# A change to a kernel

A Trainium2 kernel in Tile for eight cores. Each change is traced through the code before it is run; then its result is given, and at the end why.

## The inputs

From the reference program:

~~~python
kernel_name = 'mk_adaln_d1_jaxref_r8_2c10f5'
~~~

The reference program's inputs, by name, type and shape, before any split over the cores:

~~~text
L0_attn_hidden_states: bfloat16 [16, 256, 128]
L0_attn_Wq: bfloat16 [256, 128]
L0_attn_Wk: bfloat16 [256, 128]
L0_attn_Wv: bfloat16 [128, 128]
L0_attn_Wo: bfloat16 [128, 128]
L0_ffn_Ws: bfloat16 [128, 8]
L0_ffn_bs: bfloat16 [8]
L0_ffn_W1: bfloat16 [8, 128, 512]
L0_ffn_b1: bfloat16 [8, 512]
L0_ffn_W2: bfloat16 [8, 512, 128]
L0_ffn_b2: bfloat16 [8, 128]
L0_c: bfloat16 [16, 128]
L0_wmod: bfloat16 [128, 768]
~~~

## The kernel

This version passes the check below.

~~~python
import math
import ml_dtypes
import numpy as np
import concourse.bass as bass
from concourse import mybir
from concourse.libnrt import PhysicalAddress, get_dma_mask_from_physical, logical_to_physical_core_id
ACTF = mybir.ActivationFunctionType
ALU = mybir.AluOpType
AX = mybir.AxisListType
BF = mybir.dt.bfloat16
F32 = mybir.dt.float32
F16 = mybir.dt.float16
ALL = ("core_a", "core_b", "hbm")
ITERS = 6
NSPLIT = 2
NEARLY = 6
NDVE = 3
QKV1 = 6.0
KQ = "p"
NFILL = 10
CB = -20.0
PTB = 8.0
WTB = -19.0
BIASAT = 5
LATED = (0,)
HBANKS = [0, 1, 2, 3, 4, 5]
EBANKS = [5, 4, 3, 2, 1, 0]
W1B = 0.0
PRIO = 15.0
LAG = 3
USEP = 0
ORDER = (0, 1, 4, 2, 3, 5, 6, 7)
LATE = {"PE": 0.12, "POOL": 1.2, "DVE": 0.1, "ACT": 0.1}
LATEAT = 27.0
WINDOW = {"PE": 0.35, "POOL": 0.4, "DVE": 0.1, "ACT": 0.1}
BOOST0 = 4.0
BOOSTR = -6.0
HOW = {(0, 0): "DDPS", (0, 2): "DDPS", (1, 0): "DDPS", (1, 2): "DDPS"}
def input_shard_spec():
    return {
        "L0_attn_hidden_states": (ALL, None, None),
        "L0_c": (ALL, None),
    }
def _consts():
    p = np.arange(128)
    ident = np.eye(128, dtype=np.float32)
    tri = (p[:, None] <= p[None, :]).astype(np.float32)
    row0 = np.zeros((128, 128), np.float32)
    row0[0] = 1.0
    cb = np.concatenate([ident, tri, row0], axis=1).astype(ml_dtypes.bfloat16)
    tau = p % 16
    onehot = (tau[:, None] == np.arange(16)[None, :]).astype(np.float32)
    even = ((p % 32) < 16).astype(np.float32)
    s = [16.0 ** -(k + 1) for k in range(ITERS + 1)]
    tb = [tau * (s[k + 1] - s[k]) for k in range(ITERS - 1)] + [-tau * s[ITERS - 1]]
    tb = np.stack([tau * s[0], tau * s[1]] + tb[1:], axis=1)
    blk = (p[:, None] // 8 == np.arange(4)[None, :]).astype(np.float32)
    cf = np.concatenate([ident, even[:, None], 1.0 - even[:, None], tb, blk], axis=1).astype(np.float32)
    return cb, cf, onehot.astype(np.float16)
def _order(tasks, banks):
    last_w, readers = {}, {}
    for i, t in enumerate(tasks):
        d = set()
        for k in t["r"]:
            if k in last_w:
                d.add(last_w[k])
        for k in t["w"]:
            if k in last_w:
                d.add(last_w[k])
            d |= readers.get(k, set())
        for k in t["r"]:
            readers.setdefault(k, set()).add(i)
        for k in t["w"]:
            last_w[k] = i
            readers[k] = set()
        d.discard(i)
        t["deps"] = d
    n = len(tasks)
    tail = [0.0] * n
    succ = [[] for _ in range(n)]
    for i, t in enumerate(tasks):
        for j in t["deps"]:
            succ[j].append(i)
    for i in range(n - 1, -1, -1):
        t = tasks[i]
        tail[i] = t["dur"] + t["lat"] + max([tail[j] for j in succ[i]], default=0.0)
    users = {}
    for i, t in enumerate(tasks):
        for b in t["uses"]:
            users.setdefault(b, set()).add(i)
    where = {}
    bank_free = {b: 0.0 for bs in banks.values() for b in bs}
    holder = {}
    free, end, done = {}, {}, set()
    pe, rows = [-1], [0.0] * 4
    left = set(range(n))
    while left:
        cand = []
        for i in left:
            t = tasks[i]
            if any(j not in done for j in t["deps"]):
                continue
            st = max([t["at"], free.get(t["eng"], 0.0)] + [end[j] for j in t["deps"]])
            if t["eng"] == "PE":
                row = t["mode"]
                if row < 0 <= pe[0]:
                    st = max(st, max(rows) + 0.11)
                elif pe[0] < 0 <= row:
                    st = st + 0.11
                if row >= 0:
                    st = max(st, rows[row])
            if t["alloc"]:
                st = max(st, min(bank_free[b] for b in banks[t["alloc"][1]]))
                if st == float("inf"):
                    continue
            cand.append((st, i))
        assert cand, "no task can start"
        first = min(cand)
        eng = tasks[first[1]]["eng"]
        lim = first[0] + (LATE if first[0] > LATEAT else WINDOW).get(eng, 0.0)
        best, i = max(
            (c for c in cand if tasks[c[1]]["eng"] == eng and c[0] <= lim),
            key=lambda c: (tasks[c[1]]["prio"] or tail[c[1]] + tasks[c[1]]["boost"], -c[1]),
        )
        t = tasks[i]
        t["start"] = best
        fin = best + t["dur"]
        free[t["eng"]] = fin
        end[i] = fin + t["lat"]
        if t["eng"] == "PE":
            pe[0] = t["mode"]
            if t["mode"] >= 0:
                rows[t["mode"]] = best + 0.43
        if t["alloc"]:
            name, g = t["alloc"][:2]
            b = min(banks[g], key=lambda z: (bank_free[z], z))
            bank_free[b] = float("inf")
            where[name] = b
            t["bank"] = b
        done.add(i)
        left.discard(i)
        for nm in t["uses"]:
            users[nm].discard(i)
            if not users[nm]:
                b = where[nm]
                bank_free[b] = fin + 0.15
    return sorted(range(n), key=lambda i: (tasks[i]["start"], i))
def kernel(tc, ins, outs):
    nc = tc.nc
    x_in = ins["L0_attn_hidden_states"]
    out = outs[0]
    cb_np, cf_np, oh_np = _consts()
    cb_d = nc.inline_tensor(cb_np, name="cb_table")
    cf_d = nc.inline_tensor(cf_np, name="cf_table")
    oh_d = nc.inline_tensor(oh_np, name="oh_table")
    NF = cf_np.shape[1]
    ET = mybir.EngineType
    from contextlib import ExitStack
    with ExitStack() as ctx:
        sb = ctx.enter_context(tc.tile_pool(name="sb", bufs=1))
        BANKS = {"p": [0, 1, 2, 3, 4, 5], "o": [6, 7], "h": HBANKS, "e": EBANKS}
        bank = [
            ctx.enter_context(tc.tile_pool(name=f"bank{i}", bufs=1, space=bass.MemoryType.PSUM)) for i in range(8)
        ]
        ctx.enter_context(tc.manual_schedule(engines={ET.PE, ET.Activation, ET.DVE, ET.SP, ET.Pool}))
        names = set()
        def tile(shape, dt, name):
            assert name not in names
            names.add(name)
            return sb.tile(shape, dt, name=name)
        x = tile([128, 4, 128], BF, "x")
        cT = tile([128, 2], BF, "cT")
        cb = tile([128, 384], BF, "cb")
        wq = tile([128, 2, 128], BF, "wq")
        wkk = tile([128, 2, 128], BF, "wkk")
        wv = tile([128, 128], BF, "wv")
        wo = tile([128, 128], BF, "wo")
        wmod = tile([128, 768], BF, "wmod")
        cf = tile([128, NF], F32, "cf")
        oh = tile([128, 16], F16, "oh")
        xp = tile([128, 2, 2, 128], BF, "xp")
        ws = tile([128, 8], BF, "ws")
        bs = tile([128, 8], BF, "bs")
        b1 = tile([128, 8, 4], BF, "b1")
        b2 = tile([32, 128], BF, "b2")
        w1 = tile([128, 8, 512], BF, "w1")
        w2 = tile([128, 8, 4, 128], BF, "w2")
        ones = tile([128, 128], BF, "ones")
        neghalf = tile([128, 4], F32, "neghalf")
        vaug = tile([128, 4, 16, 9], BF, "vaug")
        every = tile([128, 2, 8, 256], BF, "every")
        dummy = tile([128, 512], BF, "dummy")
        xv = x_in[:].rearrange("b (i p) d -> p (b i) d", p=128)
        nc.sync.dma_start(out=x[:, 0:2], in_=xv[:, 0:2])
        with nc.allow_non_contiguous_dma(reason="256 elements"):
            nc.sync.dma_start(out=cT[:], in_=ins["L0_c"][:].rearrange("b d -> d b"))
        nc.sync.dma_start(out=cb[:], in_=cb_d[:, :])
        nc.sync.dma_start(out=wkk[:], in_=ins["L0_attn_Wk"][:].rearrange("(p g) i -> p g i", g=2))
        nc.sync.dma_start(out=wq[:], in_=ins["L0_attn_Wq"][:].rearrange("(p g) i -> p g i", g=2))
        nc.sync.dma_start(out=wmod[:], in_=ins["L0_wmod"][:, :])
        nc.sync.dma_start(out=x[:, 2:4], in_=xv[:, 2:4])
        nc.sync.dma_start(out=wv[:], in_=ins["L0_attn_Wv"][:, :])
        nc.gpsimd.dma_start(out=cf[:], in_=cf_d[:, :])
        nc.gpsimd.dma_start(out=wo[:], in_=ins["L0_attn_Wo"][:, :])
        steps = [tile([128, 16], F32, f"steps{k}") for k in range(ITERS)]
        for k in range(ITERS):
            nc.gpsimd.memset(steps[k][:], 16.0 ** -(k + 1))
        nc.vector.memset(ones[:], 1.0)
        nc.vector.memset(dummy[:], 0.0)
        nc.gpsimd.memset(every[:], 0.0)
        nc.vector.memset(neghalf[:], -0.5)
        nc.vector.memset(bs[:], 0.0)
        nc.vector.memset(vaug[:], 1.0)
        nc.sync.dma_start(out=xp[:], in_=x_in[:].rearrange("b (q j) d -> q b j d", j=2))
        nc.sync.dma_start(out=ws[:], in_=ins["L0_ffn_Ws"][:, :])
        nc.sync.dma_start(out=bs[0:1, :], in_=ins["L0_ffn_bs"][:].unsqueeze(0))
        nc.sync.dma_start(out=b1[:], in_=ins["L0_ffn_b1"][:].rearrange("e (p c) -> p e c", c=4))
        for i in range(4):
            nc.sync.dma_start(out=b2[8 * i : 8 * i + 8, :], in_=ins["L0_ffn_b2"][:, :])
        nc.sync.dma_start(out=oh[:], in_=oh_d[:, :])
        for h in range(2):
            nc.sync.dma_start(
                out=w1[:, 4 * h : 4 * h + 4, :],
                in_=ins["L0_ffn_W1"][:].rearrange("e d f -> d e f")[:, 4 * h : 4 * h + 4, :],
            )
            nc.sync.dma_start(
                out=w2[:, 4 * h : 4 * h + 4, :, :],
                in_=ins["L0_ffn_W2"][:].rearrange("e (p c) d -> p e c d", c=4)[:, 4 * h : 4 * h + 4],
            )
        identb = cb[:, 0:128]
        tri = cb[:, 128:256]
        row0 = cb[:, 256:384]
        identf = cf[:, 0:128]
        even = cf[:, 128:129]
        odd = cf[:, 129:130]
        tab = cf[:, 130 : 131 + ITERS]
        blk = cf[0:32, 131 + ITERS : 135 + ITERS]
        tri4 = tri.unsqueeze(1).to_broadcast([128, 4, 128])
        warm = tile([128, 1], F32, "warm")
        nc.scalar.activation(warm[:], ones[:, 0:1], ACTF.Gelu_apprx_tanh)
        hT = tile([128, 512], BF, "hT")
        qT = tile([128, 2, 512], BF, "qT")
        kF = tile([128, 2, 512], BF, "kF")
        kE = tile([128, 2, 512], BF, "kE")
        kO = tile([128, 2, 512], BF, "kO")
        yT = tile([128, 512], BF, "yT")
        x1 = tile([128, 4, 128], F32, "x1")
        h2T = tile([128, 512], BF, "h2T")
        wT = tile([128, 5, 128], BF, "wT")
        wog = tile([128, 2, 128], BF, "wog")
        modc = tile([128, 2, 2, 2], F32, "modc")
        gcol = tile([128, 2], F32, "gcol")
        g = tile([128, 2, 128], F32, "g")
        tasks = []
        P = {}
        base_boost = [0.0]
        def T(eng, dur, fn, r=(), w=(), lat=0.1, alloc=None, uses=(), at=0.0, boost=0.0, mode=-1, prio=None):
            boost = boost + base_boost[0]
            uses = list(uses)
            if alloc:
                uses.append(alloc[0])
            tasks.append(
                dict(
                    eng=eng, dur=dur, fn=fn, r=list(r), w=list(w), lat=lat, alloc=alloc, uses=uses, at=at,
                    boost=boost, mode=mode, prio=prio,
                )
            )
        def PE(fn, cols, **k):
            T("PE", max(cols / 1200.0, 0.027), fn, **k)
        def PEW(fn, cols, **k):
            T("PE", 0.03 + cols / 2400.0, fn, **k)
        def ACT(fn, cols, ap=0, **k):
            T("ACT", 0.05 + cols / 1200.0 + 0.093 * ap, fn, **k)
        def DVE(fn, cols, rate=960.0, fix=0.068, **k):
            T("DVE", fix + cols / rate, fn, **k)
        def POOL(fn, dur, **k):
            T("POOL", dur, fn, **k)
        for key, when in (
            ("x0", 2.65), ("cT", 2.7), ("cb", 3.1), ("wk", 3.3), ("wq", 3.5), ("wmod", 4.1), ("x1in", 4.4), ("wv", 4.6),
            ("cf", 3.6), ("wo", 4.6), ("xp", 6.0), ("ws", 6.0), ("bs", 6.0), ("b1", 6.5), ("b2", 6.5), ("oh", 6.5),
            ("w1a", 9.0), ("w2a", 10.6), ("w1b", 12.2), ("w2b", 13.8),
        ):
            T("dma_" + key, 0.0, None, w=[key], at=when, lat=0.0)
        def layernorm(tag, src, srckeys, b, k, dst, dkey):
            mv = tile([128, 2, 2], F32, f"mv{tag}")
            st = tile([128, 2, 6], F32, f"st{tag}")
            ve = tile([128, 2], F32, f"ve{tag}")
            rs = tile([128, 2], F32, f"rs{tag}")
            xh = tile([128, 2, 128], BF, f"xh{tag}")
            for i in range(2):
                DVE(lambda i=i: nc.vector.bn_stats(st[:, i, :], src[:, i, :]), 128, r=srckeys, w=[f"st{tag}{i}"])
            for i in range(2):
                DVE(lambda i=i: nc.vector.bn_aggr(mv[:, i, :], st[:, i, :]), 7, r=[f"st{tag}{i}"], w=[f"mv{tag}{i}"])
            mvk = [f"mv{tag}0", f"mv{tag}1"]
            DVE(
                lambda: nc.vector.tensor_scalar(ve[:], mv[:, :, 1], 1e-5, None, op0=ALU.add),
                2, r=mvk, w=[f"ve{tag}"],
            )
            POOL(
                lambda: nc.gpsimd.tensor_tensor(rs[:], ve[:], neghalf[:, 0:2], op=ALU.pow),
                0.67, r=[f"ve{tag}"], w=[f"rs{tag}"],
            )
            for i in range(2):
                DVE(
                    lambda i=i: nc.vector.tensor_scalar(
                        xh[:, i, :], src[:, i, :], mv[:, i, 0:1], rs[:, i : i + 1], op0=ALU.subtract, op1=ALU.mult
                    ),
                    128, fix=0.11, r=[f"rs{tag}"] + srckeys, w=[f"xh{tag}{i}"],
                )
            def tr():
                for i in range(2):
                    nc.tensor.transpose(P[f"tp{tag}"][:, i * 128 : (i + 1) * 128], xh[:, i, :], identb)
            PE(tr, 256, r=[f"xh{tag}0", f"xh{tag}1", "cb"], w=[f"tp{tag}"], alloc=(f"tp{tag}", "o", [128, 256], BF))
            ACT(
                lambda: nc.scalar.activation(
                    dst[:, b * 256 : (b + 1) * 256],
                    P[f"tp{tag}"][:],
                    ACTF.Identity,
                    scale=modc[:, k, 1, b : b + 1],
                    bias=modc[:, k, 0, b : b + 1],
                ),
                256, ap=2, r=[f"tp{tag}", "modc"], w=[dkey], uses=[f"tp{tag}"],
            )
        th = tile([128, 2], F32, "th")
        sT = tile([128, 2], BF, "sT")
        ACT(lambda: nc.scalar.activation(th[:], cT[:], ACTF.Tanh, scale=0.5), 2, r=["cT"], w=["th"])
        DVE(
            lambda: nc.vector.scalar_tensor_tensor(
                out=sT[:], in0=th[:], scalar=1.0, in1=cT[:], op0=ALU.add, op1=ALU.mult
            ),
            2, r=["th", "cT"], w=["sT"],
        )
        def wtr():
            for i, src in enumerate((wq[:, 0, :], wq[:, 1, :], wkk[:, 0, :], wkk[:, 1, :])):
                nc.tensor.transpose(P["wps"][:, i, :], src, identb)
        PE(wtr, 512, r=["wq", "wk", "cb"], w=["wps"], alloc=("wps", "p", [128, 4, 128], BF))
        ACT(
            lambda: nc.scalar.copy(
                wT[:, 0:4, :].rearrange("p (m h) c -> p m (h c)", h=2).rearrange("p m (q s) -> p m q s", s=2),
                P["wps"][:].rearrange("p (m s) q -> p m q s", s=2),
            ),
            512, r=["wps"], w=["wT"], uses=["wps"],
        )
        PE(
            lambda: nc.tensor.transpose(P["wvps"][:], wv[:], identb),
            128, r=["wv", "cb"], w=["wvps"], alloc=("wvps", "p", [128, 128], BF),
        )
        ACT(lambda: nc.scalar.copy(wT[:, 4, :], P["wvps"][:]), 128, r=["wvps"], w=["wvT"], uses=["wvps"])
        def modmm():
            for jj, j in enumerate((0, 1, 3, 4, 2)):
                nc.tensor.matmul(
                    P["mod"][:, jj, :], lhsT=wmod[:, j * 128 : (j + 1) * 128], rhs=sT[:], start=True, stop=True
                )
        PE(modmm, 300, r=["wmod", "sT"], w=["mod"], alloc=("mod", "o", [128, 5, 2], F32))
        def modcopy():
            mp = P["mod"][:, 0:4, :].rearrange("p (k s) b -> p k s b", s=2)
            nc.vector.tensor_scalar(modc[:, :, 0, :], mp[:, :, 0, :], 0.5, None, op0=ALU.mult)
            nc.vector.tensor_scalar(modc[:, :, 1, :], mp[:, :, 1, :], 0.5, 1.0, op0=ALU.mult, op1=ALU.add)
        DVE(modcopy, 70, r=["mod"], w=["modc"], uses=["mod"])
        layernorm("a0", x[:, 0:2, :], ["x0"], 0, 0, hT, "hT0")
        layernorm("a1", x[:, 2:4, :], ["x1in"], 1, 0, hT, "hT1")
        gsc = tile([128, 2], F32, "gsc")
        gmc = tile([128, 2], F32, "gmc")
        def gate_cols():
            nc.vector.tensor_scalar(gsc[:], P["mod"][:, 4, :], 0.0, -0.5, op0=ALU.is_ge, op1=ALU.add)
            nc.vector.tensor_tensor(gmc[:], gsc[:], P["mod"][:, 4, :], op=ALU.mult)
            nc.vector.scalar_tensor_tensor(gcol[:], in0=gmc[:], scalar=0.25, in1=gsc[:], op0=ALU.max, op1=ALU.mult)
        DVE(gate_cols, 300, r=["mod"], w=["gcol"], uses=["mod"])
        wg = tile([128, 2, 128], BF, "wg")
        def wgate():
            for b in range(2):
                nc.vector.tensor_scalar(wg[:, b, :], wo[:], gcol[:, b : b + 1], 2.0, op0=ALU.mult, op1=ALU.mult)
        DVE(wgate, 250, r=["gcol", "wo"], w=["wg"], boost=10.0)
        def wgtr():
            for b in range(2):
                nc.tensor.transpose(P["wops"][:, b, :], wg[:, b, :], identb)
        PE(wgtr, 256, r=["wg", "cb"], w=["wops"], boost=10.0, alloc=("wops", "p", [128, 2, 128], BF))
        ACT(lambda: nc.scalar.copy(wog[:], P["wops"][:]), 256, r=["wops"], w=["wog"], boost=10.0, uses=["wops"])
        def grow():
            for b in range(2):
                nc.tensor.matmul(
                    P["g_ps"][:, b, :],
                    lhsT=sT[:, b : b + 1].to_broadcast([128, 128]),
                    rhs=wmod[:, 640:768],
                    start=True,
                    stop=True,
                )
        gsb = tile([128, 2, 128], F32, "gsb")
        gs = tile([128, 2, 128], F32, "gs")
        gm = tile([128, 2, 128], F32, "gm")
        PE(grow, 256, r=["sT", "wmod"], w=["g_ps"], alloc=("g_ps", "p", [128, 2, 128], F32))
        ACT(lambda: nc.scalar.copy(gsb[:], P["g_ps"][:]), 256, r=["g_ps"], w=["gsb"], uses=["g_ps"])
        POOL(
            lambda: nc.gpsimd.tensor_scalar(gs[:], gsb[:], 0.0, -0.5, op0=ALU.is_ge, op1=ALU.add),
            1.03, r=["gsb"], w=["gs"],
        )
        POOL(lambda: nc.gpsimd.tensor_tensor(gm[:], gs[:], gsb[:], op=ALU.mult), 0.7, r=["gs", "gsb"], w=["gm"])
        POOL(
            lambda: nc.gpsimd.tensor_scalar(gm[:], gm[:], 0.25, 2.0, op0=ALU.max, op1=ALU.mult), 1.03, r=[], w=["gm"]
        )
        POOL(lambda: nc.gpsimd.tensor_tensor(g[:], gm[:], gs[:], op=ALU.mult), 0.7, r=["gs", "gm"], w=["g"])
        b1f = tile([128, 8, 4], F32, "b1f")
        POOL(lambda: nc.gpsimd.tensor_copy(b1f[:], b1[:]), 0.15, r=["b1"], w=["b1f"])
        w2g = tile([128, 8 - NEARLY, 2, 4, 128], BF, "w2g")
        def gated_layers(e):
            i = e - NEARLY
            for b in range(2):
                POOL(
                    lambda b=b: nc.gpsimd.tensor_tensor(
                        w2g[:, i, b], w2[:, e], g[:, b, :].unsqueeze(1).to_broadcast([128, 4, 128]), op=ALU.mult
                    ),
                    1.11, r=["w2a" if e < 4 else "w2b", "g"], w=[f"w2g{e}{b}"], boost=-9,
                )
        for e in range(NEARLY, 8):
            gated_layers(e)
        b2g = tile([32, 2, 128], F32, "b2g")
        b2k = tile([32, 4, 128], BF, "b2k")
        POOL(
            lambda: nc.gpsimd.tensor_tensor(
                b2g[:], b2[:].unsqueeze(1).to_broadcast([32, 2, 128]), g[0:32], op=ALU.mult
            ),
            0.62, r=["b2", "g"], w=["b2g"], boost=-30,
        )
        POOL(
            lambda: nc.gpsimd.tensor_tensor(
                b2k[:].rearrange("p (b j) d -> p b j d", j=2), b2g[:].unsqueeze(2).to_broadcast([32, 2, 2, 128]),
                blk.rearrange("p (b j) -> p b j", j=2).unsqueeze(3).to_broadcast([32, 2, 2, 128]), op=ALU.mult,
            ),
            1.1, r=["b2g", "cf"], w=["b2k"], boost=-30,
        )
        UNITS = ((0, 0), (0, 1), (1, 1))
        A = {}
        AVN = {}
        def attention(b):
            cols = slice(b * 256, (b + 1) * 256)
            def kmm():
                for gg in range(2):
                    nc.tensor.matmul(
                        P[f"k{b}"][:, gg, :], lhsT=wT[:, 2 + gg, :], rhs=hT[:, cols], start=True, stop=True
                    )
            def qmm():
                for gg in range(2):
                    nc.tensor.matmul(P[f"q{b}"][:, gg, :], lhsT=wT[:, gg, :], rhs=hT[:, cols], start=True, stop=True)
            mid = base_boost[0]
            base_boost[0] = max(mid, QKV1)
            PE(kmm, 512, r=["wT", f"hT{b}"], w=[f"k{b}"], alloc=(f"k{b}", KQ, [128, 2, 256], F32))
            PE(qmm, 512, r=["wT", f"hT{b}"], w=[f"q{b}"], alloc=(f"q{b}", KQ, [128, 2, 256], F32))
            ACT(lambda: nc.scalar.copy(kF[:, :, cols], P[f"k{b}"][:]), 512, r=[f"k{b}"], w=[f"kF{b}"], uses=[f"k{b}"])
            ACT(
                lambda: nc.scalar.activation(qT[:, :, cols], P[f"q{b}"][:], ACTF.Copy, scale=0.25),
                512, r=[f"q{b}"], w=[f"qT{b}"], uses=[f"q{b}"],
            )
            for nm, kk, col in (("kE", kE, even), ("kO", kO, odd)):
                DVE(
                    lambda kk=kk, col=col: nc.vector.tensor_scalar(
                        kk[:, :, cols], kF[:, :, cols], col, None, op0=ALU.mult
                    ),
                    512, rate=3840.0, fix=0.13, r=[f"kF{b}", "cf"], w=[f"{nm}{b}"],
                )
            def vmm():
                for i in range(2):
                    nc.tensor.matmul(
                        P[f"v{b}"][:, i, :, :].rearrange("p h e -> p (h e)"),
                        lhsT=hT[:, b * 256 + i * 128 : b * 256 + (i + 1) * 128],
                        rhs=wT[:, 4, :],
                        start=True,
                        stop=True,
                    )
            PE(vmm, 256, r=["wvT", f"hT{b}"], w=[f"v{b}"], alloc=(f"v{b}", "o", [128, 2, 16, 8], F32))
            DVE(
                lambda: nc.vector.tensor_copy(vaug[:, 2 * b : 2 * b + 2, :, 0:8], P[f"v{b}"][:]),
                256, r=[f"v{b}"], w=[f"va{b}"], uses=[f"v{b}"],
            )
            base_boost[0] = mid
            def unit(u, r):
                si, ti = UNITS[u]
                key = f"s{b}{u}{r}"
                def smm():
                    for hh in range(4):
                        gg, par = hh // 2, hh % 2
                        nc.tensor.matmul(
                            P[key][:, hh, :],
                            lhsT=(kE, kO)[par][32 * r : 32 * r + 32, gg, b * 256 + si * 128 : b * 256 + (si + 1) * 128],
                            rhs=qT[32 * r : 32 * r + 32, gg, b * 256 + ti * 128 : b * 256 + (ti + 1) * 128],
                            start=True,
                            stop=True,
                        )
                T(
                    "PE", 0.06, smm, r=[f"kE{b}", f"kO{b}", f"qT{b}"], w=[key], lat=0.47,
                    alloc=(key, "p", [128, 4, 128], F32), mode=r,
                )
                a = tile([128, 4, 128], BF, f"A{b}{u}{r}")
                A[b, u, r] = a
                ak = f"A{b}{u}{r}"
                how = "A" if si != ti else HOW[(b, u)][r]
                sq = lambda: nc.scalar.activation(a[:], P[key][:], ACTF.Square, bias=1.0)
                if how == "A":
                    ACT(sq, 512, r=[key], w=[ak], uses=[key])
                elif how in "DP":
                    ACT(sq, 512, r=[key], w=[ak + "r"], uses=[key])
                    if how == "D":
                        DVE(
                            lambda: nc.vector.tensor_tensor(a[:], a[:], tri4, op=ALU.mult),
                            512, rate=1920.0, r=[ak + "r", "cb"], w=[ak],
                        )
                    else:
                        POOL(
                            lambda: nc.gpsimd.tensor_tensor(a[:], a[:], tri4, op=ALU.mult),
                            1.107, r=[ak + "r", "cb"], w=[ak],
                        )
                else:
                    DVE(
                        lambda: nc.vector.scalar_tensor_tensor(
                            a[:], in0=P[key][:], scalar=1.0, in1=tri4, op0=ALU.add, op1=ALU.mult
                        ),
                        512, r=[key, "cb"], w=[ak + "r"], uses=[key],
                    )
                    if how == "S":
                        DVE(
                            lambda: nc.vector.tensor_tensor(a[:], a[:], a[:], op=ALU.mult),
                            512, rate=1920.0, r=[ak + "r"], w=[ak],
                        )
                    else:
                        POOL(
                            lambda: nc.gpsimd.tensor_tensor(a[:], a[:], a[:], op=ALU.mult),
                            1.107, r=[ak + "r"], w=[ak],
                        )
            def attend(ti):
                nm = f"av{b}{ti}"
                srcs = ((0, 0),) if ti == 0 else ((1, 0), (2, 1))
                def init():
                    avf = P[nm][:].rearrange("p h e -> p (h e)")
                    for n, (u, si) in enumerate(srcs):
                        nc.tensor.matmul(
                            avf,
                            lhsT=tri if si == ti else ones[:],
                            rhs=vaug[:, 2 * b + si, :, :].rearrange("p h e -> p (h e)"),
                            start=n == 0,
                            stop=False,
                            skip_group_check=True,
                        )
                    AVN[nm] = len(srcs)
                def avmm(u, si):
                    if nm not in AVN:
                        init()
                    AVN[nm] -= 1
                    for r in range(4):
                        for hh in range(4):
                            head = (hh // 2) * 8 + 2 * r + hh % 2
                            nc.tensor.matmul(
                                P[nm][:, head, :],
                                lhsT=A[b, u, r][:, hh, :],
                                rhs=vaug[:, 2 * b + si, head, :],
                                start=False,
                                stop=AVN[nm] == 0 and r == 3 and hh == 3,
                                skip_group_check=True,
                            )
                parts = []
                for n, (u, si) in enumerate(srcs[::-1]):
                    key = f"{nm}_{u}"
                    T(
                        "PE", 0.43 + (0.12 * len(srcs) if n == 0 else 0), lambda u=u, si=si: avmm(u, si),
                        r=["cb", f"va{b}"] + [f"A{b}{u}{r}" for r in range(4)] + parts, w=[key],
                        alloc=(nm, "o", [128, 16, 9], F32) if n == 0 else None, uses=[nm] if n else [], boost=2.0,
                    )
                    parts.append(key)
                dn = tile([128, 16], F32, f"dn{b}{ti}")
                rc = tile([128, 16], F32, f"rc{b}{ti}")
                y = tile([128, 16, 8], BF, f"y{b}{ti}")
                DVE(
                    lambda: nc.vector.tensor_scalar(dn[:], P[nm][:, :, 8], 2e-12, None, op0=ALU.add),
                    16, r=parts, w=[f"dn{b}{ti}"], uses=[nm], lat=0.13,
                )
                DVE(lambda: nc.vector.reciprocal(rc[:], dn[:]), 100, r=[f"dn{b}{ti}"], w=[f"rc{b}{ti}"], lat=0.13)
                DVE(
                    lambda: nc.vector.tensor_tensor(
                        y[:], P[nm][:, :, 0:8], rc[:].unsqueeze(2).to_broadcast([128, 16, 8]), op=ALU.mult
                    ),
                    128, r=[f"rc{b}{ti}"] + parts, w=[f"y{b}{ti}"], uses=[nm],
                )
                PE(
                    lambda: nc.tensor.transpose(P[f"yt{b}{ti}"][:], y[:].rearrange("p h e -> p (h e)"), identb),
                    128, r=[f"y{b}{ti}", "cb"], w=[f"yt{b}{ti}"], alloc=(f"yt{b}{ti}", "o", [128, 128], BF),
                )
                ACT(
                    lambda: nc.scalar.copy(yT[:, b * 256 + ti * 128 : b * 256 + (ti + 1) * 128], P[f"yt{b}{ti}"][:]),
                    128, r=[f"yt{b}{ti}"], w=[f"yT{b}{ti}"], uses=[f"yt{b}{ti}"],
                )
            for r in range(4):
                unit(0, r)
            for r in range(4):
                unit(2, r)
            for r in range(4):
                unit(1, r)
            attend(0)
            attend(1)
            def omm():
                yv = yT[:, b * 256 : (b + 1) * 256].rearrange("p (q j) -> p j q", j=2)
                for j in range(2):
                    nc.tensor.matmul(P[f"o{b}"][:, j, :], lhsT=yv[:, j, :], rhs=wog[:, b, :], start=True, stop=True)
            PE(
                omm, 256, r=[f"yT{b}0", f"yT{b}1", "wog"], w=[f"o{b}"], alloc=(f"o{b}", "o", [128, 2, 128], F32)
            )
            x1b = x1[:, 2 * b : 2 * b + 2, :]
            DVE(
                lambda: nc.vector.tensor_tensor(x1b, P[f"o{b}"][:], xp[:, b, :, :], op=ALU.add),
                256, r=[f"o{b}", "xp"], w=[f"x1_{b}"], uses=[f"o{b}"],
            )
            layernorm(f"b{b}", x1b, [f"x1_{b}"], b, 1, h2T, f"h2T{b}")
        PR = [tile([128, 2, 8, 16], F32, f"pr{b}") for b in range(2)]
        pT = tile([128, 512], F32, "pT")
        def router(b):
            def lmm():
                l_ps = P[f"l{b}"]
                nc.tensor.matmul(
                    l_ps[:],
                    lhsT=row0,
                    rhs=bs[:].unsqueeze(1).to_broadcast([128, 2, 8]),
                    start=True,
                    stop=False,
                    skip_group_check=True,
                )
                for j in range(2):
                    nc.tensor.matmul(
                        l_ps[:, j, :],
                        lhsT=h2T[:, (2 * b + j) * 128 : (2 * b + j + 1) * 128],
                        rhs=ws[:],
                        start=False,
                        stop=j == 1,
                        skip_group_check=True,
                    )
            PE(lmm, 120, r=["cb", "bs", "ws", f"h2T{b}"], w=[f"l{b}"], alloc=(f"l{b}", "o", [128, 2, 8], F32))
            lm = tile([128, 2], F32, f"lm{b}")
            ls = tile([128, 2, 8], F32, f"ls{b}")
            t = tile([128, 2, 8], F32, f"t{b}")
            es = tile([128, 2], F32, f"es{b}")
            er = tile([128, 2], F32, f"er{b}")
            DVE(
                lambda: nc.vector.reduce_max(lm[:], P[f"l{b}"][:], axis=AX.X),
                16, r=[f"l{b}"], w=[f"lm{b}"], uses=[f"l{b}"], lat=0.13,
            )
            DVE(
                lambda: nc.vector.tensor_tensor(
                    ls[:], P[f"l{b}"][:], lm[:].unsqueeze(2).to_broadcast([128, 2, 8]), op=ALU.subtract
                ),
                16, r=[f"l{b}", f"lm{b}"], w=[f"ls{b}"], uses=[f"l{b}"],
            )
            ACT(
                lambda: nc.scalar.activation(t[:], ls[:], ACTF.Tanh, scale=0.25), 16, r=[f"ls{b}"], w=[f"t{b}"]
            )
            es_ = [tile([128, 2, 8], F32, f"e{n}{b}") for n in range(4)]
            pr = PR[b]
            DVE(
                lambda: nc.vector.tensor_scalar(es_[0][:], t[:], -1.0, 1.0, op0=ALU.mult, op1=ALU.add),
                16, r=[f"t{b}"], w=[f"e0{b}"], lat=0.13,
            )
            DVE(lambda: nc.vector.reciprocal(es_[1][:], es_[0][:]), 100, r=[f"e0{b}"], w=[f"e1{b}"], lat=0.13)
            DVE(
                lambda: nc.vector.scalar_tensor_tensor(
                    es_[2][:], in0=t[:], scalar=1.0, in1=es_[1][:], op0=ALU.add, op1=ALU.mult
                ),
                16, r=[f"t{b}", f"e1{b}"], w=[f"e2{b}"], lat=0.13,
            )
            for j in range(2):
                DVE(
                    lambda j=j: nc.vector.scalar_tensor_tensor(
                        es_[3][:, j, :], in0=es_[2][:, j, :], scalar=1.0, in1=es_[2][:, j, :], op0=ALU.mult,
                        op1=ALU.mult, accum_out=es[:, j : j + 1],
                    ),
                    16, r=[f"e2{b}"], w=[f"e3{b}{j}"], lat=0.13,
                )
            DVE(lambda: nc.vector.reciprocal(er[:], es[:]), 10, r=[f"e3{b}0", f"e3{b}1"], w=[f"er{b}"], lat=0.13)
            for j in range(2):
                DVE(
                    lambda j=j: nc.vector.tensor_scalar(
                        pr[:, j], es_[3][:, j, :].unsqueeze(2).to_broadcast([128, 8, 16]), er[:, j : j + 1], None,
                        op0=ALU.mult,
                    ),
                    128, r=[f"er{b}"], w=[f"p{b}{j}"],
                )
            def ptr():
                for j in range(2):
                    nc.tensor.transpose(
                        P[f"pT{b}"][:, j * 128 : (j + 1) * 128], pr[:, j, :, :].rearrange("p e t -> p (e t)"), identf
                    )
            PE(ptr, 500, r=[f"p{b}0", f"p{b}1", "cf"], w=[f"pT{b}"], alloc=(f"pT{b}", "o", [128, 256], F32), boost=PTB)
            DVE(
                lambda: nc.vector.tensor_copy(pT[:, b * 256 : (b + 1) * 256], P[f"pT{b}"][:]),
                256, r=[f"pT{b}"], w=[f"pTs{b}"], uses=[f"pT{b}"], boost=PTB,
            )
        base_boost[0] = BOOST0
        attention(0)
        base_boost[0] = BOOSTR
        router(0)
        base_boost[0] = 0.0
        attention(1)
        router(1)
        pall = tile([128, 512], F32, "pall")
        thr_all = tile([128, 8], F32, "thr_all")
        fin = tile([128, 4, 128], BF, "fin")
        oe = tile([128, NEARLY, 4, 128], BF, "oe")
        sc = tile([128, 8, 4, 128], BF, "sc")
        wgt = tile([128, 4, 8], F32, "wgt")
        sel = tile([128, 4, 8], F32, "sel")
        with tc.collective(
            replica_groups=[list(range(8))], shared_outs=[pall[:], thr_all[:], every[:]], sems=4
        ) as cc:
            s0, s1, s2, s3 = cc.sems
            INC = []
            def send_p(b):
                cols = slice(256 * b, 256 * b + 256)
                INC.append(
                    cc.remote_dma_broadcast_einops(
                        pall[:, cols], pT[:, cols], remote_sem=s0, rearrange="R (S q) c -> S (R q) c", sizes={"q": 16}
                    )
                )
                if b:
                    cc.wait_inc(s0, sum(INC), acquire=[pall[:]])
            POOL(lambda: send_p(0), 0.1, r=["pTs0"], w=["pall0"], lat=0.0, boost=30)
            POOL(lambda: send_p(1), 0.1, r=["pTs1", "pall0"], w=["pall"], lat=1.7, boost=30)
            S = {"thr": tab[:, 0:1]}
            junk = tile([128, 512], F32, "junk")
            def count(it):
                cnt = tile([128, 1], F16, f"cnt{it}")
                with nc.allow_low_precision(reason="counts up to 512 are exact in fp16"):
                    nc.vector.tensor_scalar(
                        junk[:], pall[:], S["thr"], 0.0, op0=ALU.is_ge, op1=ALU.add, accum_out=cnt[:]
                    )
                S["cnt"] = cnt
            def total(it):
                nc.tensor.matmul(
                    P[f"c{it}"][:], lhsT=S["cnt"][:].to_broadcast([128, 128]), rhs=oh[:], start=True, stop=True
                )
            def narrow(it):
                nxt = tile([128, 1], F32, f"thr{it + 1}")
                jk = tile([128, 16], F32, f"jk{it}")
                nc.vector.scalar_tensor_tensor(
                    jk[:], in0=P[f"c{it}"][:], scalar=511.5, in1=steps[it][:], op0=ALU.is_ge, op1=ALU.mult,
                    accum_out=nxt[:],
                )
                S["thr"] = nxt[:]
            def rebase(it):
                if it == 0:
                    nc.vector.tensor_copy(steps[0][:, 0:1], tab[:, 1:2])
                else:
                    nc.vector.tensor_tensor(steps[it][:, 0:1], S["thr"], tab[:, it + 1 : it + 2], op=ALU.add)
            DVE(lambda: rebase(0), 1, r=["cf"], w=["rb0"])
            for it in range(ITERS):
                DVE(lambda it=it: count(it), 512, fix=0.13, r=["pall", f"th{it}"], w=[f"cnt{it}"], boost=50)
                T(
                    "PE", 0.1, lambda it=it: total(it), r=[f"cnt{it}", "oh"], w=[f"c{it}"],
                    alloc=(f"c{it}", "o", [128, 16], F32), boost=50,
                )
                DVE(
                    lambda it=it: narrow(it), 16, r=[f"c{it}", f"rb{it}"], w=[f"th{it + 1}"], uses=[f"c{it}"], boost=50,
                    lat=0.13,
                )
                if it + 1 < ITERS:
                    DVE(lambda it=it: rebase(it + 1), 1, r=[f"th{it + 1}", f"cnt{it + 1}"], w=[f"rb{it + 1}"], boost=50)
            def send_thr():
                inc = cc.remote_dma_broadcast_einops(
                    thr_all[:].unsqueeze(2), S["thr"], remote_sem=s1, repeat="R p f -> S p R f"
                )
                cc.wait_inc(s1, inc, acquire=[thr_all[:]])
            POOL(send_thr, 0.1, r=[f"th{ITERS}"], w=["thr"], lat=1.3, boost=50)
            def weights(b):
                p0 = PR[b][:, :, :, 0]
                sb_ = sel[:, 2 * b : 2 * b + 2, :]
                nc.vector.tensor_tensor(sb_, p0, thr_all[:].unsqueeze(1).to_broadcast([128, 2, 8]), op=ALU.is_ge)
                nc.vector.tensor_tensor(wgt[:, 2 * b : 2 * b + 2, :], sb_, p0, op=ALU.mult)
            for b in range(2):
                T("DVE", 0.25, lambda b=b: weights(b), r=["thr", f"p{b}0", f"p{b}1"], w=[f"wgt{b}"], boost=50 - b)
            wgtb = tile([128, 32], BF, "wgtb")
            wgtT = tile([32, 128], BF, "wgtT")
            DVE(lambda: nc.vector.tensor_copy(wgtb[:], wgt[:].rearrange("p i e -> p (i e)")), 32, r=["wgt0", "wgt1"], w=["wgtb"], boost=-8.0)
            PEW(
                lambda: nc.tensor.matmul(P["wT"][:], lhsT=wgtb[:], rhs=identb, start=True, stop=True),
                128, r=["wgtb", "cb"], w=["wTp"], alloc=("wT", "o", [32, 128], F32),
            )
            DVE(lambda: nc.vector.tensor_copy(wgtT[:], P["wT"][:]), 128, r=["wTp"], w=["wgtT"], uses=["wT"], boost=WTB)
            units = [(e, 0, 2) for e in range(NSPLIT)] + [(e, 2, 2) for e in range(NSPLIT)]
            units += [(e, 0, 4) for e in range(NSPLIT, 8)]
            def combine(b):
                cn = f"comb{b}"
                ii = slice(2 * b, 2 * b + 2)
                bb = -1.0 * b + CB
                for e in range(8):
                    if e == 7 and b in LATED:
                        DVE(
                            lambda: nc.vector.tensor_tensor(
                                sc[:, 7, ii], P[f"oe{late[7]}"][:, ii], wgt[:, ii, 7].unsqueeze(2).to_broadcast([128, 2, 128]),
                                op=ALU.mult,
                            ),
                            256, r=[f"wgt{b}"] + [f"oe{late[7]}c{c}" for c in range(4)],
                            w=[f"sc7_{2 * b}", f"sc7_{2 * b + 1}"], uses=[f"oe{late[7]}"], boost=bb + 2.0,
                        )
                        continue
                    if e >= NEARLY:
                        for j in range(2):
                            ACT(
                                lambda e=e, j=j: nc.scalar.activation(
                                    sc[:, e, 2 * b + j, :], P[f"oe{late[e]}"][:, 2 * b + j, :], ACTF.Copy,
                                    scale=wgt[:, 2 * b + j, e : e + 1],
                                ),
                                128, ap=1, r=[f"wgt{b}"] + [f"oe{late[e]}c{c}" for c in range(4)],
                                w=[f"sc{e}_{2 * b + j}"], uses=[f"oe{late[e]}"], boost=bb,
                            )
                        continue
                    def scale(e=e):
                        (nc.vector if e < NDVE else nc.gpsimd).tensor_tensor(
                            sc[:, e, ii], oe[:, e, ii], wgt[:, ii, e].unsqueeze(2).to_broadcast([128, 2, 128]),
                            op=ALU.mult,
                        )
                    rk = [f"wgt{b}"] + [f"oes{e}_{i}" for i in (2 * b, 2 * b + 1)]
                    wk = [f"sc{e}_{i}" for i in (2 * b, 2 * b + 1)]
                    if e < NDVE:
                        DVE(scale, 256, r=rk, w=wk, boost=bb)
                    else:
                        POOL(scale, 0.55, r=rk, w=wk, boost=bb)
                parts = []
                for n, e in enumerate(ORDER):
                    if n == BIASAT:
                        PEW(
                            lambda: nc.tensor.matmul(
                                P[cn][:].rearrange("p i d -> p (i d)"), lhsT=wgtT[:],
                                rhs=b2k[:, ii].rearrange("p i d -> p (i d)"), start=False, stop=False,
                            ),
                            256, r=["wgtT", "b2k", f"{cn}_0"], w=[cn + "b"], uses=[cn], boost=bb,
                        )
                        parts.append(cn + "b")
                    PEW(
                        lambda n=n, e=e: nc.tensor.matmul(
                            P[cn][:], lhsT=identb, rhs=sc[:, e, ii], start=n == 0, stop=n == 7
                        ),
                        256, r=["cb", f"sc{e}_{2 * b}", f"sc{e}_{2 * b + 1}"] + parts[-1:], w=[f"{cn}_{n}"],
                        uses=[cn] if n else [], alloc=None if n else (cn, "o", [128, 2, 128], F32), boost=bb,
                    )
                    parts.append(f"{cn}_{n}")
                DVE(
                    lambda: nc.vector.tensor_tensor(fin[:, ii, :], P[cn][:], x1[:, ii, :], op=ALU.add),
                    256, r=parts + [f"x1_{b}"], w=[f"fin{2 * b}", f"fin{2 * b + 1}"], uses=[cn], boost=bb,
                )
            def unit_ffn(n_u, e, i0, n):
                first = sum(u[2] for u in units[:n_u])
                half = "w1a" if e < 4 else "w1b"
                hk = [f"h2T{b}" for b in range(2) if i0 <= 2 * b < i0 + n]
                H = tile([128, 4, n * 128], BF, f"H{n_u}")
                on = f"oe{n_u}"
                for c in range(4):
                    hn = f"h{n_u}_{c}"
                    def w1mm(c=c, hn=hn):
                        nc.tensor.matmul(
                            P[hn][:],
                            lhsT=w1[:, e, :].rearrange("d (f c) -> d c f", c=4)[:, c, :],
                            rhs=h2T[:, i0 * 128 : (i0 + n) * 128],
                            start=True,
                            stop=True,
                        )
                    def gelu(c=c, hn=hn):
                        nc.scalar.activation(
                            H[:, c, :], P[hn][:], ACTF.Gelu_apprx_tanh, bias=b1f[:, e, c : c + 1]
                        )
                    def w2mm(c=c):
                        for i in range(n):
                            nc.tensor.matmul(
                                P[on][:, i, :],
                                lhsT=H[:, c, i * 128 : (i + 1) * 128],
                                rhs=w2g[:, e - NEARLY, i // 2, c, :] if e >= NEARLY else w2[:, e, c, :],
                                start=c == 0 and i == 0,
                                stop=i == n - 1 and c == 3,
                                skip_group_check=True,
                            )
                    bo = -0.3 * n_u
                    slot = first + c * n / 4
                    pr1 = PRIO - 0.57 * slot if n_u >= USEP else None
                    pr2 = PRIO - 0.57 * (slot + LAG) if n_u >= USEP else None
                    PEW(w1mm, n * 128, boost=bo + W1B, prio=pr1, r=[half] + hk, w=[hn], alloc=(hn, "h", [128, n * 128], F32))
                    ACT(gelu, n * 128, ap=1, boost=bo, prio=pr1, r=[hn, "b1f"], w=[f"H{n_u}_{c}"], uses=[hn])
                    w2k = [f"w2g{e}0", f"w2g{e}1"] if e >= NEARLY else ["w2a" if e < 4 else "w2b"]
                    PEW(
                        w2mm, boost=bo, prio=pr2, cols=n * 128, r=[f"H{n_u}_{c}"] + w2k + ([on + "c0"] if c else []),
                        w=[f"{on}c{c}"], alloc=(on, "e", [128, n, 128], F32) if c == 0 else None,
                        uses=[on] if c else [],
                    )
                allc = [f"{on}c{c}" for c in range(4)]
                if e < NEARLY:
                    for i in range(i0, i0 + n, 2):
                        DVE(
                            lambda i=i: nc.vector.tensor_tensor(
                                oe[:, e, i : i + 2, :], P[on][:, i - i0 : i - i0 + 2, :],
                                g[:, i // 2, :].unsqueeze(1).to_broadcast([128, 2, 128]), op=ALU.mult,
                            ),
                            256, r=allc + ["g"], w=[f"oes{e}_{i}", f"oes{e}_{i + 1}"], uses=[on],
                        )
            n_u = 0
            late = {}
            for e, i0, n in units:
                unit_ffn(n_u, e, i0, n)
                late[e] = n_u
                n_u += 1
            for b in range(2):
                combine(b)
            def send_out():
                for arm in tc.SwitchCoreId([ET.Pool], n=256):
                    rank = arm.logical % 8
                    chip = arm.logical - rank
                    phys = [logical_to_physical_core_id(chip + r, arm.node_id_4) for r in range(8)]
                    root = PhysicalAddress.from_phys(phys[0], node_id=arm.node_id_4)
                    masks = [get_dma_mask_from_physical(p, phys[0]) for p in phys]
                    for b in range(2):
                        cc.remote_dma(
                            every[:, b, rank, :],
                            fin[:, 2 * b : 2 * b + 2, :].rearrange("p i d -> p (i d)"),
                            remote_sem=(s2, s3)[b],
                            pid=root.pnc,
                            routing_id=root.rid,
                            dma_engine_mask=masks[rank],
                        )
                    if rank == 0:
                        for b in range(2):
                            cc.wait_inc((s2, s3)[b], sum(m.bit_count() for m in masks), acquire=[every[:, b]])
            POOL(send_out, 0.1, r=[f"fin{i}" for i in range(4)], w=["every"], lat=3.0)
            for k in range(NFILL):
                T(
                    "PE", 0.25, lambda k=k: nc.tensor.matmul(
                        P[f"fill{k}"][:], lhsT=ones[:], rhs=dummy[:], start=True, stop=True
                    ),
                    r=["y11"], w=[f"fill{k}"], alloc=(f"fill{k}", "p", [128, 512], F32), boost=-100.0,
                )
            for i in _order(tasks, BANKS):
                t = tasks[i]
                if t["alloc"]:
                    name, _, shape, dt = t["alloc"]
                    P[name] = bank[t["bank"]].tile(shape, dt, name=name, tag="t")
                if t["fn"]:
                    t["fn"]()
        ov = out[:].rearrange("(r b) (q j) d -> b q r (j d)", r=8, j=2)
        for b in range(2):
            nc.sync.dma_start(out=ov[b], in_=every[:, b])
~~~

## The check

Each version is built for the chip and then run in the instruction-level simulator with its race detector on. The run must end, and the outputs must be finite and agree with the reference within bounds. A version can fail by a data race, a semaphore race, a deadlock, NaN or inf, wrong values, a read of memory that it has not written, or a refusal by the build. The simulator fills memory that was never written with NaN and refuses most reads of bytes that still belong to an earlier tile. Tile gives a tile its slot at its first write; tiles of one tag take their slots in the order in which the code first writes them, while other ready work may be reordered; a deadlock over slots is found when the kernel is built.

## Change 1, to the kernel above

~~~diff
--- before.py
+++ after.py
@@ -207,10 +207,10 @@
             nc.gpsimd.memset(steps[k][:], 16.0 ** -(k + 1))
         nc.vector.memset(ones[:], 1.0)
         nc.vector.memset(dummy[:], 0.0)
-        nc.gpsimd.memset(every[:], 0.0)
         nc.vector.memset(neghalf[:], -0.5)
         nc.vector.memset(bs[:], 0.0)
         nc.vector.memset(vaug[:], 1.0)
+        nc.vector.memset(every[:].rearrange("p b r f -> p (b r f)").bitcast(F32), 0.0)
         nc.sync.dma_start(out=xp[:], in_=x_in[:].rearrange("b (q j) d -> q b j d", j=2))
         nc.sync.dma_start(out=ws[:], in_=ins["L0_ffn_Ws"][:, :])
         nc.sync.dma_start(out=bs[0:1, :], in_=ins["L0_ffn_bs"][:].unsqueeze(0))
~~~

### Trace

1. The diff has one hunk in two parts. It removes `nc.gpsimd.memset(every[:], 0.0)` from the Pool queue. It adds, after the `vaug` memset, `nc.vector.memset(every[:].rearrange("p b r f -> p (b r f)").bitcast(F32), 0.0)`. The only buffer touched is `every`, shape [128, 2, 8, 256] in BF. No PSUM bank, semaphore, tag or tile size changes.

2. Shape of the new operand. `every` is allocated alone under its name in pool `sb`, and the whole tile is taken. Per partition it holds 2 * 8 * 256 = 4096 bf16 elements, or 8192 bytes. Strides for b, r, f are 2048, 256 and 1, so r's step equals f's 256 and b's step equals 8 * 256. The merge `(b r f)` is therefore one run of step 1. As F32 it has 4096 / 2 = 2048 elements, with no remainder. The first word covers `every[:, 0, 0, 0:2]`, a middle word, 1024, starts at element 2048 = `every[:, 1, 0, 0]`, and word 2047 covers elements 4094 and 4095, the end of `every[:, 1, 7]`. Every byte is covered and none beyond.

3. Is the operand legal for VectorE? The destination is SBUF, which VectorE may write, and all 128 partitions come from dim 0. An fp32 operand must start on a multiple of 4 bytes. The tile begins at a slot that the allocator pads to 32*128B, and the view starts at offset 0 of it. The Trainium skill's VectorE page describes reissuing a zero memset with 4-byte elements over a whole number of words at a 4-byte-aligned SBUF address. The conditions match; here the dtype is F32 instead of uint32, and the bit pattern of 0.0 in fp32 is four zero bytes. Read back as bf16, each half is +0.0. The value is unchanged.

4. Who reads those bytes? The final `nc.sync.dma_start(out=ov[b], in_=every[:, b])` reads all of `every[:, b]` on each core. On cores with `rank != 0` no peer sends into `every`, because `root` is built from `phys[0]`. There the memset is the only writer, so it must have landed before the store. The store reads the same tile through `every[:, b]`, and Tile records a read-after-write on that tile, from VectorE now instead of Pool. The engine change means the completion wait is on a DVE tick. No NaN can remain, since step 2 covers all bytes.

5. On rank 0, can a peer's write land before the memset, which now sits on another engine than the remote DMAs? The remote writes are `cc.remote_dma(every[:, b, rank, :], ...)`, sent by eight cores. The collective is opened with `shared_outs=[pall[:], thr_all[:], every[:]]`, so `every` is declared as a target, and the memset precedes that `with` in the code. The ready signal that peers wait for follows the local accesses to shared outputs, and Tile inserts the wait across engines. Its body is not printed. The printed declaration names the whole `every[:]`, which overlaps the bitcast view in every byte, so the ordering does not depend on Pool having been the writer.

6. There is also a second chain. A sender reaches `send_out` only after `fin0..3`, which needs `wgt0` and `wgt1`, hence `thr`. `send_thr` waits on `s1` for the increments of all eight cores, including rank 0's. Rank 0's threshold comes from its `narrow(5)` on DVE, issued after the memset on that same queue. VectorE is strict FIFO, so the memset precedes any such threshold in start, and many dependent DVE operations separate the two.

7. Neighbours on DVE. Before the memset stands `vaug`'s, after it the first scheduled task, the `sT` or `bn_stats` work. None touches `every`. It has no input, waits on nothing, and so cannot close a cycle. It costs about 2048 / 0.96 ≈ 2.1 µs, delaying DVE. `_order` uses model times only to fix the instruction order and each PSUM tile's bank; both are unchanged, and real waits carry the data dependencies.

8. Neighbours on Pool. With the removal, the `steps[k]` memsets come before the first POOL task, `rs` for a layernorm. It reads `ve` and `neghalf`, both from DVE, and so did not rely on the removed memset. No printed wait or semaphore count names it; `s0..s3` sums involve only remote increments. Shared port use between VectorE and GpSimd only blocks one of them for a time.

9. Nothing found leads to a fault. The riskiest access is the peers' write into rank 0's `every` against the DVE memset; `shared_outs=[pall[:], thr_all[:], every[:]]` closes it, backed by the threshold exchange. Residual doubt lies in whether the bitcast view is tracked as the same bytes. The forecast is a pass.

Verdict before the run: it passes the check (chance of passing: 92 in 100).

### Result

The version passed the check.

## Why change 1 passed

A near version read memory that it had not written, or went out of bounds:

~~~text
concourse.bass_interp.WorkerFailure: Worker process crashed during simulation: 2 (exit code 1), 3 (exit code 1), 4 (exit code 1), 5 (exit code 1), 6 (exit code 1), 7 (exit code 1), 8 (exit code 1)
Worker 2 raised RuntimeError: Attempt to read data for sbuf tensor every_143 (id: 26) accessed memory that's uninitialized
(The other workers' errors are in this exception's `raised`, and on stderr.)
~~~

From that version to this one:

~~~diff
--- before.py
+++ after.py
@@ -211,4 +211,5 @@
         nc.vector.memset(bs[:], 0.0)
         nc.vector.memset(vaug[:], 1.0)
+        nc.vector.memset(every[:].rearrange("p b r f -> p (b r f)").bitcast(F32), 0.0)
         nc.sync.dma_start(out=xp[:], in_=x_in[:].rearrange("b (q j) d -> q b j d", j=2))
         nc.sync.dma_start(out=ws[:], in_=ins["L0_ffn_Ws"][:, :])
~~~

The easiest break is the final store. On the non-root cores no peer writes into `every`: the sends in `send_out` go to `root`, built from `phys[0]`. Yet every core runs `nc.sync.dma_start(out=ov[b], in_=every[:, b])`, which reads all eight rank slots. The only writer there is the zero fill, so the added `nc.vector.memset(every[:].rearrange("p b r f -> p (b r f)").bitcast(F32), 0.0)` has to cover every byte. It does: 2 * 8 * 256 = 4096 bf16 elements, 8192 bytes, or 2048 fp32 words per partition, and a zero word is two bf16 zeros.

The near version differs from this one by that line alone. Without it, worker 2 stopped with "Attempt to read data for sbuf tensor every_143 (id: 26) accessed memory that's uninitialized", and workers 2 to 8 crashed while worker 1 is not listed. That fits seven cores without incoming data and one root, whose eight senders fill all the slots; the message does not name the reading instruction, but the final store is the only printed read of `every`.

The rule, that bytes must be written before a read, comes from the message. Moving the fill from Pool to VectorE keeps it, because Tile orders the store behind whichever engine wrote the tile.

On a chip. No chip run of this version is shown, and a pass in the simulator leaves that open.

The trace in hindsight. The forecast was right. Steps 2 and 4 decided it: full coverage, and the fill as sole writer on the non-root cores. The near version's run confirms step 4, and the pass settles step 9's doubt whether the bitcast view is tracked as the same bytes, for the simulator.

Step 8 names `rs` as the first POOL task without working out `_order`. The model times bear it out: layernorm `a0` starts from `x0` at 2.65 and reaches `rs` at about 3.5, while the g chain (`gs`, `gm`) needs `wmod`, which is there only at 4.1.

Step 6 is false in "`send_thr` waits on `s1`". The `cc.wait_inc` there only declares the count and executes nothing; the later reads of `thr_all`, in `weights`, wait for it. The chain still holds, because `fin` needs `wgt0` and `wgt1`, which `weights` writes.

Step 5 rested on a ready signal whose body is not printed.

To carry over. When a zero fill of a shared buffer moves to another engine and a wider dtype, recount its bytes against every later read, above all on cores that receive no remote data, where the fill is the only writer.
